# A change to a kernel

A Trainium2 kernel in raw Bass. Each change is traced through the code before it is run; then its result is given, and at the end why.

## The kernel

This version passes the check below. Parts that the changes do not touch are left out, as marked.

~~~python
from contextlib import ExitStack
import concourse.bass as bass
from concourse import mybir
F32 = mybir.dt.float32
I32 = mybir.dt.int32
U8 = mybir.dt.uint8
ALU = mybir.AluOpType
ACT = mybir.ActivationFunctionType
AX = mybir.AxisListType
P = 128
D = 64
N = 100000
E = 50000
C = 49
CE = 1024
EP = C * CE
T = EP // P
L = 512
R = EP // L
G = 98
NI = G // 2
NP_ = G * 1024
ROWS = EP + NP_
FAR = float(1 << 20)
# ... lines 25 to 31 left out
def staged(eng, count, depth, body):
    for j in range(HEAD):
        body(j, j % RING)
    loops = (count - 4 - HEAD) // RING
    with eng.Fori(0, loops) as i:
        for q in range(RING):
            body(RING * i + HEAD + q, q)
    for j in range(HEAD + RING * loops, count + depth):
        body(j, j % RING)
def live(c, count):
    return not isinstance(c, int) or 0 <= c < count
def is_below(n, count):
    return isinstance(n, int) and n < count
def is_last(n, count):
    return isinstance(n, int) and n == count - 1
# ... lines 47 to 50 left out
class Chain:
    def __init__(self, eng, sem, first):
        self.eng, self.sem, self.value = eng, sem, first
    def then(self, ins):
        ins.then_inc(self.sem, 1)
        self.value = self.value + 1
        self.eng.wait_ge(self.sem, self.value)
def bc(ap, axis, shape):
    return ap.unsqueeze(axis).to_broadcast(shape)
def settle(eng, tick):
    eng.sem_inc(tick, 1)
# ... lines 62 to 66 left out
def slot_rows(table, c):
    return table[bass.ds(NP_ + c * CE, CE)].rearrange("(p j) d -> p (j d)", p=P)
def row_bytes(rows, first, count, c, half):
    at = bass.ds(c * CE + half * L, L)
    if count == 1:
        return rows[first, at].unsqueeze(0).to_broadcast([D, L])
    return rows[first:first + count, at].unsqueeze(0).to_broadcast([D, count, L])
class Mem:
    pass
HR, HZ, HN, IR, IZ, IN = range(6)
WK = 6
ATT = 10
NT = 11
def allocate(nc, ctx, ins, out):
    m = Mem()
    def sb(name, shape, dt=F32):
        return ctx.enter_context(nc.sbuf_tensor(name, shape, dt))
    def dram(name, shape, dt=F32):
        return nc.dram_tensor(name, shape, dt, kind="Internal").ap()
    m.ins, m.out = ins, out
# ... lines 87 to 97 left out
    m.gf = sb("gf", [R, L])
    m.gn = sb("gn", [R, L])
    m.pf = sb("pf", [R, L])
    m.pn = sb("pn", [R, L])
    m.ident = sb("ident", [P, P])
    m.center = sb("center", [P, P])
    m.wT = sb("wT", [P, NT, P])
    m.w_node = sb("w_node", [P, 2, P])
    m.w_top = sb("w_top", [P, 3, P])
    m.w_bot = sb("w_bot", [D, 3, P])
    m.w_att = sb("w_att", [P, P])
    m.bias = sb("bias", [P, 12])
# ... lines 110 to 127 left out
B_R, B_Z, B_HN, B_IN, B_K, B_3, B_TMP = 0, 1, 2, 3, 4, 8, 9
def set_up(nc, m):
    ins = m.ins
    sems = []
    def sem(name):
        sems.append(nc.alloc_semaphore(name))
        return sems[-1]
    with ExitStack() as ctx:
        def sb(name, shape, dt=F32):
            return ctx.enter_context(nc.sbuf_tensor(name, shape, dt))
        def ps(name, shape):
            return ctx.enter_context(nc.psum_tensor(name, shape, F32))
        raw = sb("raw", [R, 6, L], I32)
        ewf = sb("ewf", [R, L])
        u8 = sb("u8", [R, 6, L], U8)
        flat = sb("flat", [R, 3, L])
# ... lines 144 to 149 stand in the diff
        nt_f = sb("nt_f", [groups, 1024])
        nt = sb("nt", [P, 8], I32)
        slot_f = sb("slot_f", [P, T])
        tab = sb("tab", [P, 3, T])
        pt = [ps(f"su_pt{k}", [P, 512]) for k in range(4)]
# ... lines 155 to 162 stand in the diff
        s_flat = sem("su_flat")
        s_pt = sem("su_turned")
        s_wt = sem("su_w_turned")
# ... lines 166 to 200 stand in the diff
            eng.dma_start(to[full:full + 1, 0:rest], ins[name][full * L:E].rearrange("(o j) -> o j", o=1)).then_inc(s, 16)
        @block.sync
# ... lines 203 to 253 stand in the diff
                mm.then_inc(s_pt, 1)
            pe.wait_ge(s_nt, 1)
            for k in range(8):
                at = k // 4 * 512 + k % 4 * groups
                mm = pe.transpose(pw[:, at:at + groups], nt_f[:, k::8], m.ident[0:groups, 0:groups])
            mm.then_inc(s_nt, 1)
            pe.wait_ge(s_w, 16 * N_WEIGHTS)
# ... lines 261 to 266 stand in the diff
                mm = pe.matmul(pv[:, a * D:(a + 1) * D], lhsT=att_b[:, a, :], rhs=m.wT[0:D, ATT, 0:D], start=True, stop=True)
# ... lines 268 to 282 stand in the diff
            ch = Chain(dve, s_ch, 1)
            for u in range(2):
# ... lines 285 to 295 stand in the diff
            for k in range(2):
                ins_ = nc.vector.tensor_scalar(u8[:, 4 + k], raw[:, ET3], float(k + 1), None, ALU.is_equal)
            ins_.then_inc(s_u8, 1)
# ... lines 299 to 310 stand in the diff
                dve.wait_ge(s_pt, a + 1)
                to = m.ew_t if a == 3 else tab[:, a, :]
                ins_ = nc.vector.tensor_copy(to[:].rearrange("p (c k u) -> p k c u", c=C, k=4) if a == 3 else
                                             to.rearrange("p (c k u) -> p k c u", c=C, k=4),
                                             pt[a][:, 0:T].rearrange("p (k c u) -> p k c u", k=4, c=C))
            ch.then(ins_)
            dve.wait_ge(s_nt, 2)
            for k in range(2):
                nc.vector.tensor_scalar(m.labs[:, 0:groups, 4 * k:4 * k + 4, 1].rearrange("p g j -> p j g"),
                                        pw[:, 512 * k:512 * k + 4 * groups].rearrange("p (j g) -> p j g", g=groups),
                                        -2.0, 1.0, ALU.mult, ALU.add).then_inc(s_nt, 1)
            nc.vector.tensor_scalar(m.src_i[:], tab[:, 0], float(N - 1), None, ALU.min)
            nc.vector.tensor_scalar(m.dst_i[:], tab[:, 1], float(N - 1), None, ALU.min)
            nc.vector.tensor_copy(m.last_i[:], tab[:, 2])
# ... lines 325 to 333 stand in the diff
            ch.then(nc.vector.tensor_copy(m.wr[:], pv[:, D:2 * D]))
    release(nc, sems)
def gather_rows(nc, pool, table, idx, g, s_read, s_g):
    for c in range(C):
        if c >= RING:
            for s, per_chunk in s_read:
                pool.wait_ge(s, per_chunk * (c - RING + 1))
        for j in range(8):
# ... lines 342 to 347 left out
    def sb(self, name, shape, dt=F32):
        return self.ctx.enter_context(self.nc.sbuf_tensor(f"{self.tag}_{name}", shape, dt))
    def ps(self, name, shape=(P, L)):
        return self.ctx.enter_context(self.nc.psum_tensor(f"{self.tag}_{name}", list(shape), F32))
    def sem(self, name):
        self.sems.append(self.nc.alloc_semaphore(f"{self.tag}_{name}"))
        return self.sems[-1]
def scan_chunk(nc, dve, ch, c, gate, rows, out, carry):
    first = 0.0 if isinstance(c, int) and c == 0 else carry[0:D, :]
    ch.then(nc.vector.tensor_tensor_scan(out[0:D], gate[0:D], rows[0:D], first, ALU.mult, ALU.add))
    ch.then(nc.vector.tensor_copy(carry[D:P, :], out[0:D, L - 1:L]))
    ch.then(nc.vector.tensor_tensor_scan(out[D:P], gate[D:P], rows[D:P], carry[D:P, :], ALU.mult, ALU.add))
    ch.then(nc.vector.tensor_copy(carry[0:D, :], out[D:P, L - 1:L]))
def turn(pe, out, rows, ident):
    for k in range(4):
        mm = pe.transpose(out[:, k * P:(k + 1) * P], rows[:, k * P:(k + 1) * P], ident)
    return mm
def loop_pairs(eng, body):
# ... lines 366 to 368 left out
    with eng.Fori(0, loops) as i:
# ... lines 370 to 373 left out
def loop_nodes(eng, body):
    for j in range(4):
        body(j, False)
    with eng.Fori(0, X0_END - 6) as k:
# ... lines 378 to 382 left out
    with eng.Fori(0, NI - 1 - (TURN + 2)) as k:
# ... lines 384 to 389 left out
def nodes_and_sum(nc, m):
    GR = 16
    with ExitStack() as ctx:
        a = Names(nc, ctx, "nd")
        sb, ps, sem = a.sb, a.ps, a.sem
        xa = sb("xa", [P, 2, GR, D])
# ... lines 396 to 401 left out
        xb = sb("xb", [P, GR, D])
# ... lines 403 to 422 left out
        x1T = sb("x1T", [P, 2, L])
        sq1 = sb("sq1", [P, 8, D])
        st1 = sb("st1", [P, 4, 8])
        fs0 = sb("fs0", [P, 2, 8, D])
        fs0T = sb("fs0T", [P, 2, L])
        p_r, p_z = ps("p_r"), ps("p_z")
        p_n = [ps(f"p_n{stage}") for stage in range(2)]
# ... lines 430 to 436 stand in the diff
        s_sq0 = sem("x_squared")
        s_var0 = sem("x_variance")
        s_dev0 = sem("x_deviation")
        s_h0 = sem("h0_ready")
        s_hx = sem("h0_and_label_ready")
        s_hxs = [sem(f"h0_and_label_stored{h}") for h in range(2)]
        s_h0s = [sem(f"h0_stored{h}") for h in range(2)]
# ... lines 444 to 468 left out
        s_lab = [sem(f"labels_moved{k}") for k in range(2)]
# ... lines 470 to 474 left out
        s_w = sem("weighted")
# ... lines 476 to 492 left out
        whole = (N - (NI - 1) * 2048) // 1024
        part = (N - (NI - 1) * 2048 - whole * 1024) // 8
# ... lines 495 to 504 left out
        def last_pair(sp, tile, x, load, s):
            first = (NI - 1) * 2048
            for u, rows in ((0, P), (1, part)):
                t = both(tile)[0:rows, u]
                at = x[first + u * 1024:first + u * 1024 + rows * 8].rearrange("(p j) d -> p (j d)", j=8)
                if load:
                    sp.dma_start(t, at).then_inc(s, 16)
                else:
# ... lines 513 to 519 stand in the diff
                        sp.wait_ge(s_cen0, j - 1)
                        settle(sp, s_tick)
                    if is_last(j, NI):
                        last_pair(sp, xa[:, h], m.ins["x"], True, s_xa[h])
                    else:
                        sp.dma_start(both(xa[:, h]), pair_rows(m.ins["x"], j)).then_inc(s_xa[h], 16)
                if live(j - 2, NI):
                    sp.wait_ge(s_hx, j - 1)
# ... lines 528 to 573 left out
            def body(j, summing):
# ... lines 575 to 604 left out
                if live(two, NI):
                    if is_last(two, NI):
                        last_pair(sp, xb[:], m.ins["x"], True, s_xb)
                    else:
                        sp.dma_start(both(xb[:]), pair_rows(m.ins["x"], two)).then_inc(s_xb, 16)
# ... lines 610 to 635 left out
            sp.wait_ge(s_xos, 16 * (NI + 1))
        @block.gpsimd
        def _(pool):
            flat = m.ht.rearrange("n (d o) -> (n d) o", o=1)
            flat_limit = pool.to_reg(NP_ * HW - 1)
            def store_x(c):
                pool.wait_ge(s_xg[c % RING], arrived(c, c % RING, 8))
                nc.gpsimd.dma_start(m.xs[c], xg[:, c % RING]).then_inc(s_xgs[c % RING], 16)
# ... lines 644 to 650 stand in the diff
                for j in range(8):
                    nc.gpsimd.indirect_dma_start(
                        out=xg[:, c % RING, j * D:(j + 1) * D], out_offset=None, in_=m.ins["x"],
                        in_offset=bass.IndirectOffsetOnAxis(ap=m.dst_i[:, 8 * c + j:8 * c + j + 1], axis=0)).then_inc(s_xg[c % RING], 16)
                if c >= 1:
                    store_x(c - 1)
            store_x(C - 1)
            for c in range(C - RING, C):
# ... lines 659 to 661 left out
            for t in range(T):
                h = t // 8 % 2
                if t >= 16 and t % 8 == 0:
                    pool.wait_ge(s_lab[h], 128 * (t // 16))
                nc.gpsimd.indirect_dma_start(
                    out=flat, out_offset=bass.IndirectOffsetOnAxis(ap=m.lab_at[:, t:t + 1], axis=0),
                    in_=m.slot[:, t:t + 1], in_offset=None, bounds_check=flat_limit, oob_is_err=False).then_inc(s_lab[h], 16)
            for h in range(2):
                pool.wait_ge(s_lab[h], 128 * ((C + 1 - h) // 2))
# ... lines 671 to 678 left out
        def _(pe):
            def gates(i, stage, t, u):
# ... lines 681 to 705 left out
                pe.matmul(p_r[:], lhsT=m.wT[:, HR, :], rhs=f, start=True, stop=True).then_inc(s_gr[stage], 1)
# ... lines 707 to 711 left out
            def turn_out(i, stage, t, u):
                n = 4 * i + 2 * t + u
                pe.wait_ge(s_f[stage], n + 1)
                for s, count in evicted(i, stage, t, u):
                    if not (isinstance(count, int) and count <= 0):
                        pe.wait_ge(s, count)
                settle(pe, s_tick)
                turn(pe, p_out, fT[:, stage, u, t, :], m.ident[:]).then_inc(s_to[stage], 1)
# ... lines 720 to 739 left out
            def turn_in(j, u, summing):
# ... lines 741 to 755 left out
                turn(pe, p_in, f0r[:, 8 * u:8 * u + 8, :].rearrange("p a d -> p (a d)"), m.ident[:]).then_inc(s_tin, 1)
            def turn_x0(j, b):
                c = 2 * j + b
                if live(c, C):
# ... lines 760 to 766 left out
                    turn(pe, p_in, xs[:, b], m.ident[:]).then_inc(s_x0t, 1)
            def turn_messages(c, b):
                if live(c, C):
                    pe.wait_ge(s_w, c + 1)
# ... lines 771 to 773 left out
                    turn(pe, p_s[b], w[:, b].rearrange("p j d -> p (j d)"), m.ident[:]).then_inc(s_t, 1)
            def center_x1(c, b):
                if live(c, C):
                    pe.wait_ge(s_x1, c + 1)
                    for k in range(4):
                        mm = pe.matmul(p_s[b][:, k * P:(k + 1) * P], lhsT=x1T[:, b, k * P:(k + 1) * P], rhs=m.center[:], start=True, stop=True)
                    mm.then_inc(s_c, 1)
            def turn_f0(c, b, copied):
                if live(c, C):
# ... lines 783 to 787 left out
                    turn(pe, p_in, fs0[:, b].rearrange("p j d -> p (j d)"), m.ident[:]).then_inc(s_ft, 1)
# ... lines 789 to 815 left out
        def _(act):
            def norm(j, h):
# ... lines 818 to 827 left out
                if live(j, NI):
                    act.wait_ge(s_var0, j + 1)
                    nc.scalar.activation(st0[:, 2], st0[:, 1], ACT.Sqrt, bias=m.eps[:, 0:1], scale=1.0 / D).then_inc(s_dev0, 1)
            def gate(i, stage, t, u):
# ... lines 832 to 836 left out
                nc.scalar.activation(rg[:, stage, u], p_r[:], ACT.Sigmoid, bias=m.bias[:, B_R:B_R + 1]).then_inc(s_r[stage], 1)
# ... lines 838 to 840 left out
                nc.scalar.activation(zg[:, stage, u], p_z[:], ACT.Sigmoid, bias=m.bias[:, B_Z:B_Z + 1]).then_inc(s_z[stage], 1)
            def candidate(i, stage, t, u):
# ... lines 843 to 846 left out
                nc.scalar.activation(cand[:, stage, u], pre[:, stage, u], ACT.Tanh, bias=m.bias[:, B_IN:B_IN + 1]).then_inc(s_cand[stage], 1)
# ... lines 848 to 873 left out
            def deviation_x1(c):
                if live(c, C):
                    act.wait_ge(s_var1, c + 1)
                    nc.scalar.activation(st1[:, 2], st1[:, 1], ACT.Sqrt, bias=m.eps[:, 0:1], scale=1.0 / D).then_inc(s_dev1, 1)
            def weigh(c, b):
                if live(c, C):
# ... lines 880 to 882 left out
                    for k in range(8):
                        ins_ = nc.scalar.activation(w[:, b, k], g[:, b, k, 0:D], ACT.Copy, scale=m.ew_t[:, bass.ds(8 * c + k, 1)])
                    ins_.then_inc(s_w, 1)
# ... lines 886 to 893 left out
            def body(j, summing):
                one, two = j - 1, j - 2
                for q in range(8):
# ... lines 897 to 910 left out
                        take_f0_slots(window(j, 0), 0)
                    if not summing and q in (1, 5):
                        take_x0(j, q // 4)
                    if q in (3, 4) and live(j, NI):
                        take_f0(j, q - 3)
                    if summing and q % 4 == 3:
                        square_x1(window(j, q // 4), q // 4)
                    if summing and q == 2:
# ... lines 919 to 933 stand in the diff
                        dve.wait_ge(s_xa[h], landed(j, h, 1) + 16)
                    else:
                        dve.wait_ge(s_xa[h], landed(j, h, 1))
                    Chain(dve, s_ch0, 0 if is_below(j, 1) else 2 * j - 1).then(nc.vector.tensor_reduce(st0[:, 0], xa[:, h], AX.X, ALU.add))
                    nc.vector.scalar_tensor_tensor(out=cen0[:, h], in0=bc(st0[:, 0], 2, [P, GR, D]), scalar=-1.0 / D, in1=xa[:, h],
                                                   op0=ALU.mult, op1=ALU.add).then_inc(s_cen0, 1)
                if live(j - 1, NI):
                    dve.wait_ge(s_dev0, j)
                    Chain(dve, s_ch0, 2 * j if live(j, NI) else 2 * j - 1).then(nc.vector.reciprocal(st0[:, 3], st0[:, 2]))
# ... lines 943 to 945 left out
                    nc.vector.scalar_tensor_tensor(out=h0[:, 1 - h], in0=cen0[:, 1 - h], scalar=0.0, in1=bc(st0[:, 3], 2, [P, GR, D]),
                                                   op0=ALU.max, op1=ALU.mult).then_inc(s_h0, 1)
# ... lines 948 to 950 left out
            def argument(i, stage, t, u):
# ... lines 952 to 956 left out
                nc.vector.scalar_tensor_tensor(out=pre[:, stage, u], in0=p_n[stage][:], scalar=m.bias[:, B_HN:B_HN + 1], in1=rg[:, stage, u],
                                               op0=ALU.add, op1=ALU.mult).then_inc(s_pre[stage], 1)
            def update(i, stage, t, u):
# ... lines 960 to 967 left out
                ch.then(nc.vector.tensor_tensor(d, f, c, ALU.subtract))
                dve.wait_ge(s_z[stage], n + 1)
                ch.then(nc.vector.tensor_tensor(d, d, zg[:, stage, u], ALU.mult))
# ... lines 971 to 975 left out
            def add_x(i, u):
# ... lines 977 to 979 left out
                half = xb[:, 8 * u:8 * u + 8].rearrange("p j d -> p (j d)")
                nc.vector.tensor_tensor(half, half, p_out[:], ALU.add).then_inc(s_x2, 1)
            def norm2(i, q):
                if q == 3:
                    dve.wait_ge(s_x2, 2 * i + 2)
                    nc.vector.tensor_reduce(st2[:, 0], xb[:], AX.X, ALU.add).then_inc(s_ch2, 1)
                if q == 4:
# ... lines 987 to 989 left out
                    nc.vector.scalar_tensor_tensor(out=cen2[:], in0=bc(st2[:, 0], 2, [P, GR, D]), scalar=-1.0 / D, in1=xb[:],
                                                   op0=ALU.mult, op1=ALU.add).then_inc(s_cen2, 1)
                    if not is_below(i, 1):
                        dve.wait_ge(s_xos, 16 * i)
                    nc.vector.tensor_tensor(xo[:], xb[:], bc(m.bias3[:], 1, [P, GR, D]), ALU.add).then_inc(s_xo, 1)
# ... lines 995 to 998 left out
            def scale_x1(c, b):
                if live(c, C):
                    dve.wait_ge(s_dev1, c + 1)
                    Chain(dve, s_ch1, c).then(nc.vector.reciprocal(st1[:, 3], st1[:, 2]))
# ... lines 1003 to 1005 left out
                    nc.vector.scalar_tensor_tensor(out=fs0[:, b], in0=p_s[b][:].rearrange("p (j d) -> p j d", d=D), scalar=0.0,
                                                   in1=bc(st1[:, 3], 2, [P, 8, D]), op0=ALU.max, op1=ALU.mult).then_inc(s_fr, 1)
            def sum_first_half(c, b):
                if live(c, C):
# ... lines 1010 to 1015 left out
                    ch.then(nc.vector.tensor_tensor_scan(tot[0:D], gate_u8[0:D, b], p_s[b][0:D], first, ALU.mult, ALU.add))
                    ch.then(nc.vector.tensor_copy(carry[D:P, :], tot[0:D, L - 1:L]))
            def sum_second_half(c, b):
                if live(c, C):
                    ch = Chain(dve, s_scan, 4 * c + 2)
                    ch.then(nc.vector.tensor_tensor_scan(tot[D:P], gate_u8[D:P, b], p_s[b][D:P], carry[D:P, :], ALU.mult, ALU.add))
                    ch.then(nc.vector.tensor_copy(carry[0:D, :], tot[D:P, L - 1:L]))
# ... lines 1023 to 1054 left out
def graph_round(nc, m, step):
    last = step == 3
    with ExitStack() as ctx:
        a = Names(nc, ctx, f"step{step}")
        sb, ps, sem = a.sb, a.ps, a.sem
# ... lines 1060 to 1070 left out
        rows = sb("rows", [P, 2, 8, D])
# ... lines 1072 to 1084 left out
        s_w = sem("transformed")
# ... lines 1086 to 1104 left out
        def _(sp):
            def body(j, q):
# ... lines 1107 to 1113 left out
                if live(j - 3, C):
                    sp.wait_ge(s_rows, j - 2)
                    settle(sp, s_tick)
                    sp.dma_start(slot_rows(table, j - 3), rows[:, 1 - h].rearrange("p j d -> p (j d)")).then_inc(s_rs[1 - h], 16)
# ... lines 1118 to 1133 left out
        def _(pe):
            def body(j, q):
                h = q % 2
                f, agg = fT[:, 1 - h], aT[:, 1 - h]
                if live(j, C):
# ... lines 1139 to 1142 left out
                    turn(pe, p_t, g[:, q].rearrange("p j d -> p (j d)"), m.ident[:]).then_inc(s_t, 1)
                if live(j - 1, C):
# ... lines 1145 to 1148 left out
                    pe.matmul(p_r[:], lhsT=m.wT[:, HR, :], rhs=f, start=True, stop=False)
                    pe.matmul(p_n[:], lhsT=m.wT[:, HN, :], rhs=f, start=True, stop=True)
                if live(j, C):
# ... lines 1152 to 1154 left out
                    pe.matmul(p_m[h][:], lhsT=m.wT[:, WK, :], rhs=gT[:, h], start=True, stop=True).then_inc(s_w, 1)
# ... lines 1156 to 1160 left out
                if live(j - 2, C):
# ... lines 1162 to 1167 left out
                    if last:
                        for k in range(4):
                            mm = pe.matmul(p_t[:, k * P:(k + 1) * P], lhsT=fn[:, h, k * P:(k + 1) * P], rhs=m.center[:], start=True, stop=True)
                    else:
                        mm = turn(pe, p_t, fn[:, h], m.ident[:])
                    mm.then_inc(s_o, 1)
                if live(j, C):
                    transform(j, h, 2)
                if live(j - 1, C):
                    pe.wait_ge(s_scan, 4 * j)
                    pe.matmul(p_r[:], lhsT=m.wT[:, IR, :], rhs=agg, start=False, stop=True).then_inc(s_gates, 1)
# ... lines 1179 to 1184 left out
            def transform(c, h, k):
# ... lines 1186 to 1189 left out
                pe.matmul(p_w[:], lhsT=m.wT[:, WK + k, :], rhs=gT[:, h], start=True, stop=True).then_inc(s_w, 1)
            staged(pe, C, 2, body)
        @block.scalar
        def _(act):
            def body(j, q):
                h = q % 2
                if live(j, C):
                    act.wait_ge(s_t, j + 1)
                    if not is_below(j, 2):
                        act.wait_ge(s_w, 4 * (j - 1))
                    nc.scalar.copy(gT[:, h], p_t[:]).then_inc(s_gt, 1)
                    act.wait_ge(s_w, 4 * j + 1)
                    nc.scalar.activation(p_m[h][:], p_m[h][:], ACT.Identity, bias=m.bias[:, B_K:B_K + 1]).then_inc(s_wb, 1)
                    with_bias(j, 1)
                if live(j - 2, C):
# ... lines 1205 to 1207 left out
                    nc.scalar.copy(rows[:, h].rearrange("p j d -> p (j d)"), p_t[:]).then_inc(s_rows, 1)
                if live(j, C):
                    with_bias(j, 2)
                if live(j - 1, C):
# ... lines 1212 to 1214 left out
                    nc.scalar.activation(rg[:], p_r[:], ACT.Sigmoid, bias=m.bias[:, B_R:B_R + 1]).then_inc(s_r, 1)
                    act.wait_ge(s_gates, 3 * (j - 1) + 3)
                    nc.scalar.activation(p_z[:], p_z[:], ACT.Sigmoid, bias=m.bias[:, B_Z:B_Z + 1]).then_inc(s_z, 1)
                    act.wait_ge(s_pre, 2 * j)
                    nc.scalar.activation(p_i[:], pre[:], ACT.Tanh, bias=m.bias[:, B_IN:B_IN + 1]).then_inc(s_cand, 1)
                if live(j, C):
                    with_bias(j, 3)
            def with_bias(c, k):
                act.wait_ge(s_w, 4 * c + k + 1)
                if not is_below(c, 1):
                    act.wait_ge(s_sel, 3 * (c - 1) + k)
                nc.scalar.activation(wb[:, k - 1], p_w[:], ACT.Identity, bias=m.bias[:, B_K + k:B_K + k + 1]).then_inc(s_wb, 1)
            staged(act, C, 2, body)
        @block.vector
        def _(dve):
            def body(j, q):
# ... lines 1231 to 1241 left out
                if live(j - 1, C):
# ... lines 1243 to 1246 left out
                    ch.then(nc.vector.scalar_tensor_tensor(out=pre[:], in0=p_n[:], scalar=m.bias[:, B_HN:B_HN + 1], in1=rg[:],
                                                           op0=ALU.add, op1=ALU.mult))
# ... lines 1249 to 1253 left out
            def update(c, h):
                dve.wait_ge(s_cand, c + 1)
                up = Chain(dve, s_dif, 2 * c)
                up.then(nc.vector.tensor_tensor(dif[:], fT[:, h], p_i[:], ALU.subtract))
                dve.wait_ge(s_z, c + 1)
                up.then(nc.vector.tensor_tensor(dif[:], dif[:], p_z[:], ALU.mult))
# ... lines 1260 to 1262 left out
                if last:
                    ch = Chain(dve, s_up, c)
                    ch.then(nc.vector.tensor_tensor(dif[:], dif[:], p_i[:], ALU.add))
# ... lines 1266 to 1277 left out
def typed_round(nc, m):
    with ExitStack() as ctx:
        a = Names(nc, ctx, "typed")
        sb, ps, sem = a.sb, a.ps, a.sem
# ... lines 1282 to 1302 left out
        s_init = sem("init")
# ... lines 1304 to 1319 left out
        s_w = sem("transformed")
# ... lines 1321 to 1330 left out
        def _(sp):
            def load_attr(c, h):
                src = m.ins["edge_attr_32"]
                for u in range(2):
                    first = c * CE + u * L
                    if is_last(c, C):
                        whole = min(4, (E - first) // P)
                        sp.dma_start(attr[:, h, u:2 * whole:2], src[first:first + whole * P].rearrange("(k p) f -> p k f", p=P)).then_inc(s_at[h], 16)
                        if u == 1:
                            part = E - first - whole * P
                            sp.dma_start(attr[0:part, h, 2 * whole + 1], src[first + whole * P:E]).then_inc(s_at[h], 16)
                    else:
                        sp.dma_start(attr[:, h, u::2], src[bass.ds(first, L)].rearrange("(k p) f -> p k f", p=P)).then_inc(s_at[h], 16)
# ... lines 1344 to 1365 left out
            sp.wait_ge(s_init, 1)
# ... lines 1367 to 1374 left out
        def _(pe):
            def body(j, q):
                h = q % 2
                if live(j - 1, C):
# ... lines 1379 to 1383 left out
                    turn(pe, p_t, gs[:, o].rearrange("p j d -> p (j d)"), m.ident[:]).then_inc(s_t, 1)
# ... lines 1385 to 1391 left out
                    for k in range(4):
                        mm = pe.transpose(p_a[0:D, k * P:(k + 1) * P], attr[:, o, 2 * k:2 * k + 2, :].rearrange("p u f -> p (u f)"), m.ident[:])
                    mm.then_inc(s_ta, 1)
                if live(j - 2, C):
                    pe.wait_ge(s_xo, j - 1)
                    for k in range(3):
                        pe.matmul(p_w[k][:], lhsT=m.w_top[:, k, :], rhs=xo[:, h], start=False, stop=True).then_inc(s_w, 1)
                if live(j - 1, C):
# ... lines 1400 to 1402 left out
                    pe.matmul(p_n[:], lhsT=m.w_node[:, 0, :], rhs=pos[:, o], start=True, stop=False)
                    pe.matmul(p_n[:], lhsT=m.w_node[:, 1, :], rhs=neg[:, o], start=False, stop=True).then_inc(s_n, 1)
                if live(j - 3, C):
# ... lines 1406 to 1408 left out
                    for k in range(4):
                        mm = pe.matmul(p_c[1 - h][:, k * P:(k + 1) * P], lhsT=x3T[:, 1 - h, k * P:(k + 1) * P], rhs=m.center[:], start=True, stop=True)
                    mm.then_inc(s_c, 1)
                if live(j - 1, C):
# ... lines 1413 to 1416 left out
                    for k in range(3):
                        pe.matmul(p_w[k][:], lhsT=m.w_bot[:, k, :], rhs=aT[:, o], start=True, stop=False)
            staged(pe, C, 3, body)
        @block.scalar
        def _(act):
            def body(j, q):
# ... lines 1423 to 1435 left out
                if live(j, C):
# ... lines 1437 to 1439 left out
                    nc.scalar.activation(st[:, 1], st[:, 0], ACT.Sqrt, bias=m.eps[:, 0:1], scale=1.0 / D).then_inc(s_dev, 1)
                if live(j - 1, C):
                    act.wait_ge(s_ta, j)
                    if not is_below(c, 2):
                        act.wait_ge(s_w, 3 * (c - 1))
                    nc.scalar.copy(aT[:, o], p_a[0:D, :]).then_inc(s_ac, 1)
                if live(j - 2, C):
                    act.wait_ge(s_w, 3 * (j - 2) + 1)
# ... lines 1448 to 1450 left out
                if live(j - 1, C):
                    act.wait_ge(s_n, j)
                    if not is_below(c, 2):
                        act.wait_ge(s_w, 3 * (c - 1))
# ... lines 1455 to 1462 left out
        def _(dve):
            nc.vector.memset(attr[:], 0.0).then_inc(s_init, 1)
            def body(j, q):
# ... lines 1466 to 1471 left out
                if live(j - 2, C):
# ... lines 1473 to 1475 left out
                    for k in (1, 2):
                        dve.wait_ge(s_w, 3 * c + k + 1)
# ... lines 1478 to 1481 left out
                if live(j, C):
                    dve.wait_ge(s_dev, j + 1)
                    ch = Chain(dve, s_ch, 2 * j)
                    ch.then(nc.vector.reciprocal(st[:, 2], st[:, 1]))
                    ch.then(nc.vector.tensor_tensor(st[:, 3], st[:, 2], m.sgn_t[:, bass.ds(8 * j, 8)], ALU.mult))
                    if not is_below(j, 2):
                        dve.wait_ge(s_t, j - 1)
                    nc.vector.scalar_tensor_tensor(out=gs[:, h], in0=g[:, q], scalar=0.0, in1=bc(st[:, 3], 2, [P, 8, D]),
                                                   op0=ALU.max, op1=ALU.mult).then_inc(s_gs, 1)
# ... lines 1491 to 1500 left out
def logits_round(nc, m):
    with ExitStack() as ctx:
        a = Names(nc, ctx, "logits")
        sb, ps, sem = a.sb, a.ps, a.sem
# ... lines 1505 to 1547 left out
        def _(pe):
            def body(j, q):
                h = q % 2
                if live(j, C):
# ... lines 1552 to 1555 left out
                    turn(pe, p_t[h], hs[:, h].rearrange("p j d -> p (j d)"), m.ident[:]).then_inc(s_t, 1)
            staged(pe, C, 0, body)
        @block.scalar
        def _(act):
            def body(j, q):
                h = q % 2
                if live(j, C):
# ... lines 1563 to 1571 left out
                    nc.scalar.activation(st[:, :, 1], st[:, :, 0], ACT.Sqrt, bias=m.eps[:, 0:1], scale=1.0 / D).then_inc(s_dev, 1)
# ... lines 1573 to 1579 left out
        def _(dve):
            def body(j, q):
                h = q % 2
                if live(j, C):
# ... lines 1584 to 1592 left out
                    nc.vector.scalar_tensor_tensor(out=ho[:], in0=own[:, h], scalar=0.0, in1=bc(st[:, 0, 2], 2, [P, 8, D]),
                                                   op0=ALU.max, op1=ALU.mult).then_inc(s_ho, 1)
                    if not is_below(j, 2):
                        dve.wait_ge(s_t, j - 1)
                    nc.vector.scalar_tensor_tensor(out=hs[:, h], in0=g[:, q], scalar=0.0, in1=bc(st[:, 1, 2], 2, [P, 8, D]),
                                                   op0=ALU.max, op1=ALU.mult).then_inc(s_hs, 1)
                    dve.wait_ge(s_ho, j + 1)
                    nc.vector.tensor_tensor(dot[:, 0], ho[:], bc(m.wr[:], 1, [P, 8, D]), ALU.mult).then_inc(s_dot, 1)
                    dve.wait_ge(s_hs, j + 1)
                    nc.vector.tensor_tensor(dot[:, 1], hs[:, h], bc(m.wl[:], 1, [P, 8, D]), ALU.mult).then_inc(s_dot, 1)
# ... lines 1603 to 1608 left out
def attention_weights(nc, m):
    with ExitStack() as ctx:
        a = Names(nc, ctx, "aw")
        sb, ps, sem = a.sb, a.ps, a.sem
# ... lines 1613 to 1634 left out
        ident = m.ident
        @block.tensor
        def _(pe):
# ... lines 1638 to 1640 left out
            for k in range(4):
                mm = pe.transpose(p_e[:, k * P:(k + 1) * P], cols[:, 1, k, :], ident[:])
            mm.then_inc(s_t, 1)
            def row_ends(n, items):
                pe.wait_ge(s_d, n)
                for k, col in enumerate(items):
                    mm = pe.transpose(p_ends[k][:, 0:R], col, ident[0:R, 0:R])
                mm.then_inc(s_t, 1)
            def carries(n, items):
                pe.wait_ge(s_d, n)
                for k, row in enumerate(items):
                    mm = pe.transpose(p_car[:, k:k + 1], row, ident[0:1, 0:1])
                mm.then_inc(s_t, 1)
# ... lines 1654 to 1671 left out
        def _(dve):
            ch = Chain(dve, s_c, 0)
            v = nc.vector
            def take_ends(n, count):
                dve.wait_ge(s_t, n)
                for k in range(count):
                    ins_ = v.tensor_copy(ends[:, k, :], p_ends[k][:, 0:R])
# ... lines 1679 to 1691 left out
            v.tensor_tensor_scan(er[:, ::-1], m.gn[:, ::-1], fwd[:, ::-1], 0.0, ALU.mult, ALU.add).then_inc(s_d, 1)
            take_ends(2, 2)
            v.tensor_tensor_scan(run[:, 1, R - 1::-1], ends[:, 1, ::-1], ends[:, 0, ::-1], 0.0, ALU.mult, ALU.add).then_inc(s_d, 1)
# ... lines 1695 to 1706 left out
            v.tensor_tensor_scan(run[:, 1, R - 1::-1], ends[:, 3, ::-1], ends[:, 1, ::-1], -BIG, ALU.add, ALU.max).then_inc(s_d, 1)
# ... lines 1708 to 1716 left out
            v.tensor_tensor_scan(bwd[:, ::-1], m.gn[:, ::-1], e[:, ::-1], 0.0, ALU.mult, ALU.add).then_inc(s_d, 1)
            take_ends(6, 4)
            v.tensor_tensor_scan(run[:, 0, 1:R + 1], ends[:, 2, :], ends[:, 0, :], 0.0, ALU.mult, ALU.add)
            v.tensor_tensor_scan(run[:, 1, R - 1::-1], ends[:, 3, ::-1], ends[:, 1, ::-1], 0.0, ALU.mult, ALU.add).then_inc(s_d, 1)
# ... lines 1721 to 1727 left out
            v.tensor_tensor(fwd[:], bwd[:], e[:], ALU.mult).then_inc(s_d, 1)
    release(nc, a.sems)
def attend_round(nc, m):
    with ExitStack() as ctx:
        a = Names(nc, ctx, "attend")
        sb, ps, sem = a.sb, a.ps, a.sem
# ... lines 1734 to 1755 left out
        def _(sp):
            def body(j, q):
                h = q % 2
                if live(j, C):
# ... lines 1760 to 1763 left out
                    for u in range(2):
                        rows = slice(u * D, (u + 1) * D)
                        at = bass.ds(j * CE + u * L, L)
                        sp.dma_start(al[rows, h], m.alpha[0, at].unsqueeze(0).to_broadcast([D, L])).then_inc(s_in[h], 16)
                        sp.dma_start(gate[rows, h], row_bytes(m.m8, 0, 1, j, u)).then_inc(s_in[h], 16)
# ... lines 1769 to 1782 left out
        def _(pe):
            def body(j, q):
                h = q % 2
                if live(j - 1, C):
# ... lines 1787 to 1790 left out
                    turn(pe, p_o[1 - h], oT[:, 1 - h], m.ident[:]).then_inc(s_t, 1)
# ... lines 1792 to 1807 left out
        def _(dve):
            def body(j, q):
# ... lines 1810 to 1816 left out
                if live(j, C):
                    dve.wait_ge(s_in[h], landed(j, h, 6))
                    nc.vector.tensor_tensor(msg[:, h], hT[:, h], al[:, h], ALU.mult).then_inc(s_msg, 1)
# ... lines 1820 to 1853 left out
~~~

## The check

Each version is built for the chip and then run in the instruction-level simulator with its race detector on. The run must end, and the outputs must be finite and agree with the reference within bounds. A version can fail by a data race, a semaphore race, a deadlock, NaN or inf, wrong values, a read of memory that it has not written, or a refusal by the build. The simulator fills memory that was never written with NaN and refuses most reads of bytes that still belong to an earlier tile.

## Change 1, to the kernel above

~~~diff
--- before.py
+++ after.py
@@ -144,6 +144,7 @@
         raw_w = sb("raw_w", [P, NT, P])
         att = sb("att", [D, 2])
         att_b = sb("att_b", [D, 2, P])
+        bias_rows = sb("bias_rows", [12, 2, D])
         groups = N // 1024
         part = (N - groups * 1024) // 8
         nt_rows = sb("nt_rows", [groups, 1024], I32)
@@ -155,8 +156,13 @@
         pw = ps("su_pw", [P, 3 * 512])
         pv = ps("su_pv", [P, 512])
         s_fill = sem("su_fill")
-        s_edges = sem("su_edges")
+        s_idx = sem("su_index_rows")
+        s_idx_rest = sem("su_index_rests")
+        s_more = sem("su_other_rows")
+        s_more_rest = sem("su_other_rests")
+        s_lab_rest = sem("su_label_rest")
         s_w = sem("su_weights")
+        s_wfill = sem("su_weights_cleared")
         s_id = sem("su_ident")
         s_ch = sem("su_chain")
         s_u8 = sem("su_masks")
@@ -166,35 +172,32 @@
         s_wc = sem("su_w_copied")
         s_lab = sem("su_labels")
         s_nt = sem("su_types")
-        s_late = sem("su_edges_by_pool")
         s_out = sem("su_stored")
         DST, PREV, NEXT, SRC, ET4, ET3 = range(6)
         full = E // L
         rest = E - full * L
         block = ctx.enter_context(nc.Block())
-        N_EDGE, N_LATE, N_WEIGHTS = 9, 6, 65
+        N_WEIGHTS = 24
         def load_weights(eng, u):
             rows = slice(u * D, (u + 1) * D)
-            for k in range(3):
-                eng.dma_start(raw_w[rows, HR + k, rows], ins["L1_gnn_w_hh"][k * D:(k + 1) * D]).then_inc(s_w, 16)
-                eng.dma_start(raw_w[rows, IR + k, rows], ins["L1_gnn_w_ih"][k * D:(k + 1) * D]).then_inc(s_w, 16)
-            for k in range(4):
-                eng.dma_start(raw_w[rows, WK + k, rows], ins["L1_gnn_W"][k]).then_inc(s_w, 16)
+            stack = "k d e -> d k e"
+            eng.dma_start(raw_w[rows, HR:HR + 3, rows], ins["L1_gnn_w_hh"].rearrange("(k d) e -> d k e", k=3)).then_inc(s_w, 16)
+            eng.dma_start(raw_w[rows, IR:IR + 3, rows], ins["L1_gnn_w_ih"].rearrange("(k d) e -> d k e", k=3)).then_inc(s_w, 16)
+            eng.dma_start(raw_w[rows, WK:WK + 4, rows], ins["L1_gnn_W"].rearrange(stack)).then_inc(s_w, 16)
             eng.dma_start(raw_w[rows, ATT, rows], ins["L3_gnn_W"]).then_inc(s_w, 16)
             eng.dma_start(m.w_att[rows, rows], ins["L3_gnn_W"]).then_inc(s_w, 16)
-            for k in range(2):
-                eng.dma_start(m.w_node[rows, k, rows], ins["L2_gnn_W_node"][k]).then_inc(s_w, 16)
-            for k in range(3):
-                eng.dma_start(m.w_top[rows, k, rows], ins["L2_gnn_W_msg"][k, 0:D]).then_inc(s_w, 16)
-                eng.dma_start(m.w_bot[u * 32:(u + 1) * 32, k, rows], ins["L2_gnn_W_msg"][k, D:D + 32]).then_inc(s_w, 16)
-            col = "(d o) -> d o"
-            for k in range(3):
-                eng.dma_start(m.bias[rows, k:k + 1], ins["L1_gnn_b_hh"][k * D:(k + 1) * D].rearrange(col, o=1)).then_inc(s_w, 16)
-                to = B_TMP + k if k < 2 else B_IN
-                eng.dma_start(m.bias[rows, to:to + 1], ins["L1_gnn_b_ih"][k * D:(k + 1) * D].rearrange(col, o=1)).then_inc(s_w, 16)
-            for k in range(4):
-                eng.dma_start(m.bias[rows, B_K + k:B_K + k + 1], ins["L1_gnn_b"][k].rearrange(col, o=1)).then_inc(s_w, 16)
-            eng.dma_start(m.bias[rows, B_3:B_3 + 1], ins["L3_gnn_bias"].rearrange(col, o=1)).then_inc(s_w, 16)
+            eng.dma_start(m.w_node[rows, :, rows], ins["L2_gnn_W_node"].rearrange(stack)).then_inc(s_w, 16)
+            eng.dma_start(m.w_top[rows, :, rows], ins["L2_gnn_W_msg"][:, 0:D].rearrange(stack)).then_inc(s_w, 16)
+            eng.dma_start(m.w_bot[u * 32:(u + 1) * 32, :, rows], ins["L2_gnn_W_msg"][:, D:D + 32].rearrange(stack)).then_inc(s_w, 16)
+        def load_bias(eng, row, count, vector):
+            eng.dma_start(bias_rows[row:row + count], vector.unsqueeze(1).to_broadcast([count, 2, D])).then_inc(s_w, 16)
+        def load_biases(eng):
+            split = "(k d) -> k d"
+            load_bias(eng, B_R, 3, ins["L1_gnn_b_hh"].rearrange(split, d=D))
+            load_bias(eng, B_TMP, 2, ins["L1_gnn_b_ih"][0:2 * D].rearrange(split, d=D))
+            load_bias(eng, B_IN, 1, ins["L1_gnn_b_ih"][2 * D:3 * D].rearrange(split, d=D))
+            load_bias(eng, B_K, 4, ins["L1_gnn_b"])
+            load_bias(eng, B_3, 1, ins["L3_gnn_bias"].rearrange(split, d=D))
         def load_rows(eng, to, name, s):
             eng.dma_start(to[0:full], ins[name][0:full * L].rearrange("(r j) -> r j", j=L)).then_inc(s, 16)
         def load_rest(eng, to, name, s):
@@ -203,51 +206,58 @@
         def _(sp):
             dst = ins["dst"]
             sp.wait_ge(s_fill, 1)
-            load_rows(sp, raw[:, DST], "dst", s_edges)
-            sp.dma_start(raw[0:1, PREV, 1:L], dst[0:L - 1].rearrange("(o j) -> o j", o=1)).then_inc(s_edges, 16)
-            sp.dma_start(raw[1:full, PREV], dst[L - 1:full * L - 1].rearrange("(r j) -> r j", j=L)).then_inc(s_edges, 16)
-            sp.dma_start(raw[0:full, NEXT], dst[1:full * L + 1].rearrange("(r j) -> r j", j=L)).then_inc(s_edges, 16)
-            load_rest(sp, raw[:, DST], "dst", s_edges)
+            load_rows(sp, raw[:, DST], "dst", s_idx)
+            sp.dma_start(raw[0:full, NEXT], dst[1:full * L + 1].rearrange("(r j) -> r j", j=L)).then_inc(s_idx, 16)
+            sp.dma_start(raw[1:full, PREV], dst[L - 1:full * L - 1].rearrange("(r j) -> r j", j=L)).then_inc(s_more, 16)
+            load_rows(sp, raw[:, ET3], "edge_type_3", s_more)
+            sp.wait_ge(s_wfill, 1)
             load_weights(sp, 0)
+            load_biases(sp)
             sp.wait_ge(s_u8, 1)
             sp.dma_start(m.m8.rearrange("a (r j) -> r a j", j=L), u8[:]).then_inc(s_out, 16)
             sp.wait_ge(s_out, 16)
         @block.scalar
         def _(act):
             act.wait_ge(s_fill, 1)
-            load_rows(act, raw[:, SRC], "src", s_edges)
-            load_rest(act, raw[:, SRC], "src", s_edges)
-            load_rows(act, raw[:, ET4], "edge_type_4", s_edges)
-            load_rest(act, raw[:, ET4], "edge_type_4", s_edges)
+            load_rows(act, raw[:, SRC], "src", s_idx)
+            load_rows(act, raw[:, ET4], "edge_type_4", s_more)
+            load_rows(act, ewf[:], "edge_weight", s_more)
             v = ins["node_type_2"]
             act.dma_start(nt_rows[:], v[0:groups * 1024].rearrange("(g n) -> g n", n=1024)).then_inc(s_lab, 16)
-            act.dma_start(nt[0:part], v[groups * 1024:N].rearrange("(p j) -> p j", j=8)).then_inc(s_lab, 16)
+            act.wait_ge(s_wfill, 1)
             load_weights(act, 1)
             act.dma_start(att[:, 0:1], ins["L3_gnn_attn_l"].rearrange("(d o) -> d o", o=1)).then_inc(s_w, 16)
             act.dma_start(att[:, 1:2], ins["L3_gnn_attn_r"].rearrange("(d o) -> d o", o=1)).then_inc(s_w, 16)
             act.dma_start(m.bias3[:], ins["L3_gnn_bias"].rearrange("(o n) -> o n", o=1).to_broadcast([P, D])).then_inc(s_w, 16)
         @block.gpsimd
         def _(pool):
+            dst = ins["dst"]
+            pool.wait_ge(s_fill, 1)
+            load_rest(pool, raw[:, DST], "dst", s_idx_rest)
+            load_rest(pool, raw[:, SRC], "src", s_idx_rest)
+            pool.dma_start(raw[full:full + 1, NEXT, 0:rest - 1], dst[full * L + 1:E].rearrange("(o j) -> o j", o=1)).then_inc(s_idx_rest, 16)
+            pool.dma_start(raw[full:full + 1, PREV, 0:rest], dst[full * L - 1:E - 1].rearrange("(o j) -> o j", o=1)).then_inc(s_more_rest, 16)
+            pool.dma_start(raw[0:1, PREV, 1:L], dst[0:L - 1].rearrange("(o j) -> o j", o=1)).then_inc(s_more_rest, 16)
+            load_rest(pool, raw[:, ET4], "edge_type_4", s_more_rest)
+            load_rest(pool, raw[:, ET3], "edge_type_3", s_more_rest)
+            load_rest(pool, ewf[:], "edge_weight", s_more_rest)
+            pool.dma_start(nt[0:part], ins["node_type_2"][groups * 1024:N].rearrange("(p j) -> p j", j=8)).then_inc(s_lab_rest, 16)
             nc.gpsimd.memset(m.ident[:], 0.0).then_inc(s_id, 1)
+            pool.wait_ge(s_id, 1)
+            nc.gpsimd.affine_select(out=m.ident[:], in_=m.ident[:], compare_op=ALU.not_equal, fill=1.0, base=0,
+                                    pattern=[[-1, P]], channel_multiplier=1).then_inc(s_id, 1)
+            nc.gpsimd.iota(slot_f[:], [[CE, C], [1, 8]], base=0, channel_multiplier=8,
+                           allow_small_or_imprecise_dtypes=True).then_inc(s_id, 1)
             nc.gpsimd.iota(m.labs[:, :, :, 0], [[1024, G], [1, 8]], base=0, channel_multiplier=8,
                            allow_small_or_imprecise_dtypes=True).then_inc(s_id, 1)
-            nc.gpsimd.iota(slot_f[:], [[CE, C], [1, 8]], base=0, channel_multiplier=8,
-                           allow_small_or_imprecise_dtypes=True).then_inc(s_id, 1)
-            pool.wait_ge(s_id, 3)
-            nc.gpsimd.affine_select(out=m.ident[:], in_=m.ident[:], compare_op=ALU.not_equal, fill=1.0, base=0,
-                                    pattern=[[-1, P]], channel_multiplier=1).then_inc(s_id, 1)
-            dst = ins["dst"]
-            pool.wait_ge(s_fill, 1)
-            pool.dma_start(raw[full:full + 1, PREV, 0:rest], dst[full * L - 1:E - 1].rearrange("(o j) -> o j", o=1)).then_inc(s_late, 16)
-            pool.dma_start(raw[full:full + 1, NEXT, 0:rest - 1], dst[full * L + 1:E].rearrange("(o j) -> o j", o=1)).then_inc(s_late, 16)
-            for to, name in ((raw[:, ET3], "edge_type_3"), (ewf[:], "edge_weight")):
-                load_rows(pool, to, name, s_late)
-                load_rest(pool, to, name, s_late)
         @block.tensor
         def _(pe):
-            pe.wait_ge(s_id, 4)
+            pe.wait_ge(s_id, 2)
             pe.wait_ge(s_flat, 1)
             for a in range(4):
+                if a == 3:
+                    pe.wait_ge(s_more, 64)
+                    pe.wait_ge(s_more_rest, 80)
                 for k in range(4):
                     from_ = ewf[:, k * P:(k + 1) * P] if a == 3 else flat[:, a, k * P:(k + 1) * P]
                     mm = pe.transpose(pt[a][:, k * R:(k + 1) * R], from_, m.ident[0:R, 0:R])
@@ -261,6 +271,7 @@
             pe.wait_ge(s_nt, 4)
             for a in range(NT):
                 mm = pe.transpose(pw[:, a * P:(a + 1) * P], raw_w[:, a, :], m.ident[:])
+            mm = pe.transpose(pv[:, P:P + 12], bias_rows[:].rearrange("k u d -> k (u d)"), m.ident[0:12, 0:12])
             mm.then_inc(s_wt, 1)
             pe.wait_ge(s_wc, 1)
             for a in range(2):
@@ -268,15 +279,17 @@
             mm.then_inc(s_wt, 1)
         @block.vector
         def _(dve):
-            nc.vector.memset(raw[:, 0:4], int(FAR))
-            nc.vector.memset(raw[:, 4:6], 0)
-            nc.vector.memset(ewf[:], 0.0)
-            nc.vector.memset(nt[:], 0)
+            nc.vector.memset(raw[96:R, 0:4, rest - 1:L], int(FAR))
+            nc.vector.memset(raw[96:R, 4:6, rest:L], 0)
+            nc.vector.memset(raw[0:1, PREV, 0:1], int(FAR))
+            nc.vector.memset(ewf[96:R, rest:L], 0.0)
+            nc.vector.memset(nt[:], 0).then_inc(s_fill, 1)
             nc.vector.memset(raw_w[:], 0.0)
             nc.vector.memset(m.w_att[:], 0.0)
             nc.vector.memset(m.w_node[:], 0.0)
             nc.vector.memset(m.w_top[:], 0.0)
-            nc.vector.memset(m.w_bot[:], 0.0)
+            nc.vector.memset(bias_rows[:], 0.0)
+            nc.vector.memset(m.w_bot[:], 0.0).then_inc(s_wfill, 1)
             nc.vector.memset(m.eps[:], EPS)
             nc.vector.memset(m.center[:], 0.0).then_inc(s_ch, 1)
             dve.wait_ge(s_ch, 1)
@@ -285,11 +298,17 @@
                 rows = slice(u * D, (u + 1) * D)
                 ins_ = nc.vector.memset(m.center[rows, rows], -1.0 / D)
             ch.then(ins_)
-            dve.sem_inc(s_fill, 1)
-            dve.wait_ge(s_id, 4)
+            dve.wait_ge(s_id, 2)
             nc.vector.tensor_tensor(m.center[:], m.center[:], m.ident[:], ALU.add)
-            dve.wait_ge(s_edges, 16 * N_EDGE)
-            dve.wait_ge(s_late, 16 * N_LATE)
+            dve.wait_ge(s_idx, 48)
+            dve.wait_ge(s_idx_rest, 48)
+            ch.then(nc.vector.tensor_tensor(m.gn[:], raw[:, DST], raw[:, NEXT], ALU.is_equal))
+            nc.vector.tensor_copy(flat[:, 0], raw[:, SRC])
+            nc.vector.tensor_copy(flat[:, 1], raw[:, DST])
+            nc.vector.scalar_tensor_tensor(out=flat[:, 2], in0=m.gn[:], scalar=FAR, in1=raw[:, DST], op0=ALU.mult,
+                                           op1=ALU.add).then_inc(s_flat, 1)
+            dve.wait_ge(s_more, 64)
+            dve.wait_ge(s_more_rest, 80)
             nc.vector.tensor_tensor(u8[:, 0], raw[:, DST], raw[:, PREV], ALU.is_equal)
             for k in range(3):
                 nc.vector.tensor_scalar(u8[:, 1 + k], raw[:, ET4], float(k + 1), None, ALU.is_equal)
@@ -299,12 +318,9 @@
             nc.vector.tensor_tensor(m.gf[:], raw[:, DST], raw[:, PREV], ALU.is_equal)
             nc.vector.tensor_tensor(m.pf[:], raw[:, DST], raw[:, PREV, 0:1].to_broadcast([R, L]), ALU.is_equal)
             nc.vector.tensor_tensor(m.pn[:], raw[:, DST], raw[:, NEXT, L - 1:L].to_broadcast([R, L]), ALU.is_equal)
-            nc.vector.tensor_copy(flat[:, 0], raw[:, SRC])
-            nc.vector.tensor_copy(flat[:, 1], raw[:, DST])
-            ch.then(nc.vector.tensor_tensor(m.gn[:], raw[:, DST], raw[:, NEXT], ALU.is_equal))
-            nc.vector.scalar_tensor_tensor(out=flat[:, 2], in0=m.gn[:], scalar=FAR, in1=raw[:, DST], op0=ALU.mult,
-                                           op1=ALU.add).then_inc(s_flat, 1)
-            dve.wait_ge(s_lab, 32)
+            dve.wait_ge(s_id, 4)
+            dve.wait_ge(s_lab, 16)
+            dve.wait_ge(s_lab_rest, 16)
             nc.vector.tensor_scalar(m.labs[:, groups, :, 1], nt[:], -2.0, 1.0, ALU.mult, ALU.add)
             nc.vector.tensor_copy(nt_f[:], nt_rows[:]).then_inc(s_nt, 1)
             for a in range(4):
@@ -325,9 +341,10 @@
             nc.vector.tensor_scalar(m.slot[:], slot_f[:], float(NP_), None, ALU.add)
             nc.vector.tensor_scalar(m.lab_at[:], tab[:, 2], float(HW), float(D), ALU.mult, ALU.add)
             dve.wait_ge(s_w, 16 * N_WEIGHTS)
-            nc.vector.tensor_tensor(m.bias[:, B_R:B_Z + 1], m.bias[:, B_R:B_Z + 1], m.bias[:, B_TMP:B_TMP + 2], ALU.add)
             nc.vector.tensor_copy(att_b[:], bc(att[:], 2, [D, 2, P]))
             dve.wait_ge(s_wt, 1)
+            ch.then(nc.vector.tensor_copy(m.bias[:], pv[:, P:P + 12]))
+            nc.vector.tensor_tensor(m.bias[:, B_R:B_Z + 1], m.bias[:, B_R:B_Z + 1], m.bias[:, B_TMP:B_TMP + 2], ALU.add)
             nc.vector.tensor_copy(m.wT[:].rearrange("p a d -> p (a d)"), pw[:, 0:NT * P]).then_inc(s_wc, 1)
             dve.wait_ge(s_wt, 2)
             nc.vector.tensor_copy(m.wl[:], pv[:, 0:D])
@@ -430,7 +447,6 @@
         p_in, p_out = ps("p_in"), ps("p_out")
         p_s = [ps(f"p_s{b}") for b in range(2)]
         s_tick = sem("tick")
-        s_init = sem("init")
         s_xa = [sem(f"xa_loaded{h}") for h in range(2)]
         s_ch0 = sem("x_norm_chain")
         s_cen0 = sem("x_centered")
@@ -513,7 +529,6 @@
                     sp.dma_start(at, t).then_inc(s, 16)
         @block.sync
         def _(sp):
-            sp.wait_ge(s_init, 1)
             def norm(j, h):
                 if live(j, NI):
                     if not is_below(j, 2):
@@ -644,7 +659,6 @@
             def stored_x(c):
                 pool.wait_ge(s_xgs[c % RING], arrived(c, c % RING, 1))
                 pool.sem_inc(s_moved, 1)
-            pool.wait_ge(s_init, 1)
             for c in range(C):
                 if c >= RING:
                     stored_x(c - RING)
@@ -919,15 +933,10 @@
                         weigh(window(j, 1), 1)
                     if q == 6 and (summing or is_last(j, TURN)):
                         weigh(window(j, 2), 0)
-            act.wait_ge(s_init, 1)
             loop_pairs(act, norm)
             loop_nodes(act, body)
         @block.vector
         def _(dve):
-            for t in (xa, xb):
-                ins_ = nc.vector.memset(t[:], 0.0)
-            ins_.then_inc(s_init, 1)
-            dve.wait_ge(s_init, 1)
             def norm(j, h):
                 if live(j, NI):
                     if is_last(j, NI):
~~~

### Trace

1. Hunks in order.
- Adds SBUF `bias_rows` [12,2,64].
- Replaces `s_edges`/`s_late` with `s_idx`, `s_idx_rest`, `s_more`, `s_more_rest`, `s_lab_rest`, `s_wfill`.
- `N_WEIGHTS` 65 to 24, with stacked weight DMAs and biases loaded as rows.
- sync, scalar and gpsimd queues redistribute the loads. The Pool constants are reordered (`s_id`).
- PE waits `s_id` 2, adds waits before `a == 3`, and adds a transpose into `pv[:, P:P+12]`.
- DVE memsets shrink, `s_fill` moves earlier, and `gn`/`flat` are computed earlier. `m.bias` is copied from `pv`.
- `nodes_and_sum` drops `s_init`, the `xa`/`xb` memsets and four waits.

2. Padding. R = 50176/512 = 98, full = 97, rest = 336. Is every cell of `raw` written?
- DST and SRC: rows 0..96 by row loads, row 97 columns 0..335 by `load_rest`, columns 336..511 by `memset(raw[96:R, 0:4, rest - 1:L])`.
- NEXT row 97: DMA covers 0..334 and the memset 335..511, so column 335 is FAR, as before.
- NEXT row 96 ends at dst[49664], within range.
- PREV: rows 1..96 by sync, row 0 columns 1..511 by Pool, row 0 column 0 by its own memset, row 97 columns 0..335 by Pool, the rest FAR.
- ET4 = 4, ET3 = 5 and `ewf` have row 97 from 336 zeroed.

Nothing is left unwritten. Start partition 96 is a quadrant start.

3. Row 96 is also touched by those memsets. Could a memset land after the DMA? `s_fill` is attached to `memset(nt[:], 0)`, the last of five DVE instructions on a strict FIFO engine. All three queues run `wait_ge(s_fill, 1)` before writing `raw`, `ewf` or `nt`. The memsets come first.

4. Counts.
- `s_idx`: DST rows, NEXT rows, SRC rows = 48.
- `s_idx_rest`: DST, SRC, NEXT = 48.
- `s_more`: PREV rows, ET3, ET4, ewf = 64.
- `s_more_rest`: PREV rest, PREV row 0, ET4, ET3, ewf = 80.
- `s_lab` 16, `s_lab_rest` 16.
- Weights: per half hh, ih, W, ATT, w_att, w_node, w_top, w_bot = 8, so 16; plus 5 biases and 3 on scalar = 24, hence 384.

Every wait asks for the full sum, so no partial completion from another DMA can satisfy one. Hardware-generated and Pool-generated DMAs use separate semaphores here.

5. Weight stacking. `raw_w[rows, HR:HR+3, rows]` is [64,3,64] against `"(k d) e -> d k e"`, giving element (d,k,e) = row k*64+d: the old loop's placement. IR = 3..5 and WK = 6..9 likewise. `w_bot` takes message rows 64..95 to partitions u*32. Partition is dim 0 and the last dim is contiguous on both sides. The old loops fix the leading counts only as at least 2, 3 and 4; the input declarations are left out. Off-diagonal blocks need zeros: `s_wfill` is attached to the `w_bot` memset, after raw_w, w_att, w_node, w_top and bias_rows, and both weight queues wait on it.

6. Bias rows: 0..2 from b_hh, 9..10 from b_ih[0:128], 3 from b_ih[128:192], 4..7 from `L1_gnn_b`, 8 from `L3_gnn_bias`, row 11 zero. Each is repeated over u, so transposing [12,128] gives column k with u*64+d on partitions, the former `m.bias` layout. PE waits `s_w` 384 first, and `ident[0:12, 0:12]` matches K = 12.

7. Bank sharing in `pv`: 4 + 3 + 1 = 8 banks, and columns 128..139 lie in the single `pv` bank. Can the later matmuls with `start=True` into columns 0..127 meet the DVE read? PE first waits `s_wc` 1, attached to the `wT` copy, which follows the `pv` read on DVE. The read itself waits `s_wt` 1, attached to the bias transpose, last of twelve; the Trainium skill's TensorE page says matmuls complete in program order, so the `pw` results are covered too. `start` clears bits, not data.

8. DVE dependences. The Trainium skill's VectorE page warns that a same-engine read after write needs a semaphore.
- `gn` is written through `ch.then` (value 3) before `flat[:, 2]` reads it.
- The four copies from `pt` end at 4, and the bias copy goes through `ch.then` at 5 before the B_R add reads it.
- `wr` makes 6.
- Center: memset inc gives 1, block memsets 2, then the add.
- Padding written by DVE is ordered by `s_fill`, the DMAs, then `s_idx`.
- `nt` rows 84..127 follow the same way through `s_lab_rest`.

9. PE start. `s_flat` now rises before the `s_more` data. Transposes a = 0..2 read only `flat`, all three parts complete at `s_flat`. For a = 3, `ewf` is guarded by `s_more` 64 and `s_more_rest` 80. DVE does not write `flat` or `ewf` afterwards.

10. `s_id`: memset 1, Pool waits 1, affine_select 2, iotas 3 and 4. Could the `slot_f` iota's increment meet the wait for 2 before affine_select finishes? Each Q7 core starts the next instruction only after its share of the previous one, and completion needs all eight cores, so the increments come in order. The read of `ident` by affine_select has its wait. `slot_f` and `labs` are used on DVE after `wait_ge(s_id, 4)`.

11. Cycles: DVE fills without waiting; Pool needs only `s_fill` and its own `s_id`; sync and scalar need `s_fill`, then `s_wfill`; `s_u8` follows DMAs already issued. PE's `s_nt` 1 and 4 and DVE's 2 keep their old alternation. No cycle appears.

12. `nodes_and_sum` without memsets. Last pair: first = 98304, 1696 nodes remain, part = 84. Are rows 84..127 of the second half ever unwritten?
- `xa[:, 0]` takes j = 0, 2, ..., 46 in full before j = 48, so those rows hold pair 46.
- `xb` has held full pairs 0..47.

The old memset happened once at the start, so it never supplied those rows at the last trip. First reads of `xa` wait on `s_xa[h]`. The first `xb` reader's load wait is in left-out lines.

13. Waits removed with `s_init`: sync's first load into `xa`, Pool's first gather into `xg`, scalar, and DVE itself. The printed purpose was the memset of `xa`/`xb`; with it gone no writer competes with the first loads. `dst_i`, `labs` and `bias` come from the earlier Block. That Block's DMAs were all waited on: rows, rests, labels and weights by DVE, the mask store by sync through `s_out`. How the boundary in `release` is written is left out.

14. Weighing: all counts sum exactly, every padded cell has a writer, and the new PSUM use is ordered both ways. The riskiest new access is the DVE read `pv[:, P:P + 12]`, closed by `dve.wait_ge(s_wt, 1)` before it and `pe.wait_ge(s_wc, 1)` after it. The remaining doubt lies in left-out `xb` waits and input shapes. The forecast is that the version passes.

Verdict before the run: it passes the check (chance of passing: 88 in 100).

### Result

The version passed the check. It also gave the right result on a Trainium2 chip.

## Why change 1 passed

A near version was refused by the build:

~~~text
ValueError: Your last dimension for in_L1_gnn_b_hh ap.ap=[[1, 64], [64, 3]] isn't contiguous! This results in O(n) DMAs for 1 element each. Fix or silence with `dma_start(..., allow_slow_non_contiguous=True)` or `with nc.allow_non_contiguous_dma(reason=...)`, which add [1, 1] padding
  line 1822, in build: set_up(nc, m)
  line 197, in set_up: @block.sync
  line 206, in _: load_weights(sp, 0)
  line 188, in load_weights: eng.dma_start(m.bias[rows, B_R:B_R + 3], ins["L1_gnn_b_hh"].rearrange("(k d) -> d k", k=3)).then_inc(s_w, 16)
~~~

From that version to this one (the hunks that bear on the fault; 6 others are left out):

~~~diff
--- before.py
+++ after.py
@@ -145,4 +145,5 @@
         att = sb("att", [D, 2])
         att_b = sb("att_b", [D, 2, P])
+        bias_rows = sb("bias_rows", [12, 2, D])
         groups = N // 1024
         part = (N - groups * 1024) // 8
@@ -174,5 +178,5 @@
         rest = E - full * L
         block = ctx.enter_context(nc.Block())
-        N_IDX, N_MORE, N_WEIGHTS = 6, 9, 29
+        N_WEIGHTS = 24
         def load_weights(eng, u):
             rows = slice(u * D, (u + 1) * D)
@@ -186,9 +190,13 @@
             eng.dma_start(m.w_top[rows, :, rows], ins["L2_gnn_W_msg"][:, 0:D].rearrange(stack)).then_inc(s_w, 16)
             eng.dma_start(m.w_bot[u * 32:(u + 1) * 32, :, rows], ins["L2_gnn_W_msg"][:, D:D + 32].rearrange(stack)).then_inc(s_w, 16)
-            eng.dma_start(m.bias[rows, B_R:B_R + 3], ins["L1_gnn_b_hh"].rearrange("(k d) -> d k", k=3)).then_inc(s_w, 16)
-            eng.dma_start(m.bias[rows, B_TMP:B_TMP + 2], ins["L1_gnn_b_ih"][0:2 * D].rearrange("(k d) -> d k", k=2)).then_inc(s_w, 16)
-            eng.dma_start(m.bias[rows, B_IN:B_IN + 1], ins["L1_gnn_b_ih"][2 * D:3 * D].rearrange("(d o) -> d o", o=1)).then_inc(s_w, 16)
-            eng.dma_start(m.bias[rows, B_K:B_K + 4], ins["L1_gnn_b"].rearrange("k d -> d k")).then_inc(s_w, 16)
-            eng.dma_start(m.bias[rows, B_3:B_3 + 1], ins["L3_gnn_bias"].rearrange("(d o) -> d o", o=1)).then_inc(s_w, 16)
+        def load_bias(eng, row, count, vector):
+            eng.dma_start(bias_rows[row:row + count], vector.unsqueeze(1).to_broadcast([count, 2, D])).then_inc(s_w, 16)
+        def load_biases(eng):
+            split = "(k d) -> k d"
+            load_bias(eng, B_R, 3, ins["L1_gnn_b_hh"].rearrange(split, d=D))
+            load_bias(eng, B_TMP, 2, ins["L1_gnn_b_ih"][0:2 * D].rearrange(split, d=D))
+            load_bias(eng, B_IN, 1, ins["L1_gnn_b_ih"][2 * D:3 * D].rearrange(split, d=D))
+            load_bias(eng, B_K, 4, ins["L1_gnn_b"])
+            load_bias(eng, B_3, 1, ins["L3_gnn_bias"].rearrange(split, d=D))
         def load_rows(eng, to, name, s):
             eng.dma_start(to[0:full], ins[name][0:full * L].rearrange("(r j) -> r j", j=L)).then_inc(s, 16)
@@ -205,4 +213,5 @@
             sp.wait_ge(s_wfill, 1)
             load_weights(sp, 0)
+            load_biases(sp)
             sp.wait_ge(s_u8, 1)
             sp.dma_start(m.m8.rearrange("a (r j) -> r a j", j=L), u8[:]).then_inc(s_out, 16)
@@ -262,4 +272,5 @@
             for a in range(NT):
                 mm = pe.transpose(pw[:, a * P:(a + 1) * P], raw_w[:, a, :], m.ident[:])
+            mm = pe.transpose(pv[:, P:P + 12], bias_rows[:].rearrange("k u d -> k (u d)"), m.ident[0:12, 0:12])
             mm.then_inc(s_wt, 1)
             pe.wait_ge(s_wc, 1)
@@ -278,4 +289,5 @@
             nc.vector.memset(m.w_node[:], 0.0)
             nc.vector.memset(m.w_top[:], 0.0)
+            nc.vector.memset(bias_rows[:], 0.0)
             nc.vector.memset(m.w_bot[:], 0.0).then_inc(s_wfill, 1)
             nc.vector.memset(m.eps[:], EPS)
@@ -327,7 +342,8 @@
             nc.vector.tensor_scalar(m.lab_at[:], tab[:, 2], float(HW), float(D), ALU.mult, ALU.add)
             dve.wait_ge(s_w, 16 * N_WEIGHTS)
-            nc.vector.tensor_tensor(m.bias[:, B_R:B_Z + 1], m.bias[:, B_R:B_Z + 1], m.bias[:, B_TMP:B_TMP + 2], ALU.add)
             nc.vector.tensor_copy(att_b[:], bc(att[:], 2, [D, 2, P]))
             dve.wait_ge(s_wt, 1)
+            ch.then(nc.vector.tensor_copy(m.bias[:], pv[:, P:P + 12]))
+            nc.vector.tensor_tensor(m.bias[:, B_R:B_Z + 1], m.bias[:, B_R:B_Z + 1], m.bias[:, B_TMP:B_TMP + 2], ALU.add)
             nc.vector.tensor_copy(m.wT[:].rearrange("p a d -> p (a d)"), pw[:, 0:NT * P]).then_inc(s_wc, 1)
             dve.wait_ge(s_wt, 2)
~~~

The easiest place to break was the bias load. The near version wrote `m.bias[rows, B_R:B_R + 3]` from `ins["L1_gnn_b_hh"].rearrange("(k d) -> d k", k=3)`. The message prints that source as `[[1, 64], [64, 3]]`: its last dimension steps 64 elements. In this raw Bass kernel the builder refuses, in a `dma_start`, a last dimension that is not contiguous unless it is told to allow it. That rule comes from the message; the Trainium skill's DMA page adds that such a dimension lowers to one descriptor per element.

This version loads with `"(k d) -> k d"`, so d, 64 elements with step 1, is last. `unsqueeze(1).to_broadcast([count, 2, D])` puts its repeat in the middle. The stacked weights use `"k d e -> d k e"`, which keeps e last, and the build passed them.

The turn from rows to columns moves to the tensor engine: `pe.transpose(pv[:, P:P + 12], ...)`. Its input is covered by the `bias_rows` memset before `s_wfill` and by `pe.wait_ge(s_w, 16 * N_WEIGHTS)`. The sum is 2·8 + 5 + 3 = 24, against 2·13 + 3 = 29 in the near version. `dve.wait_ge(s_wt, 1)` orders the read, and `ch.then` completes the `m.bias` copy before the add. The near version's run stopped at the build, so its shared semaphores were not run.

The trace in hindsight. The forecast was right. Steps 4, 6, 7 and 8 decided it: 24 increments, the row layout, the `pv` order and chain value 5 before the add. Step 6 checks placement but does not test the last dimension of the bias loads, the point on which the near version was refused; step 5 makes that test only for the stacked weights. Steps 12 and 13 rest partly on left-out lines: the first `xb` wait and `release`. The pass in the simulator and the right result on the chip remove the doubt about the input shapes and show no fault from those left-out lines in the runs made.

To carry over. When many small loads are merged by rearranging the DRAM side, check that the last dimension still has step 1. If a transposed layout is needed, load rows and transpose on chip, then recount the semaphore total and order the new PSUM read on both sides.
